# A change to a kernel

A Trainium2 kernel in raw Bass. Each change is traced through the code before it is run; then its result is given, and at the end why.

## The inputs

The reference program's inputs, by name, type and shape:

~~~text
x: float32 [16, 128, 128]
ctx_1024: float32 [16, 128, 128]
L0_attn_gamma1: float32 [128]
L0_attn_beta1: float32 [128]
L0_attn_wq: float32 [128, 16, 8]
L0_attn_wk: float32 [128, 16, 8]
L0_attn_wv: float32 [128, 16, 8]
L0_attn_wo: float32 [16, 8, 128]
L0_attn_w1: float32 [128, 512]
L0_attn_b1: float32 [512]
L0_attn_w2: float32 [512, 128]
L0_attn_b2: float32 [128]
L0_xattn_q_w: float32 [128, 128]
L0_xattn_q_b: float32 [128]
L0_xattn_kv_w: float32 [256, 128]
L0_xattn_kv_b: float32 [256]
L0_xattn_qn_w: float32 [8]
L0_xattn_qn_b: float32 [8]
L0_xattn_kn_w: float32 [8]
L0_xattn_kn_b: float32 [8]
L0_xattn_out_w: float32 [128, 128]
L0_xattn_out_b: float32 [128]
L0_ffn_W1: float32 [8, 128, 512]
L0_ffn_b1: float32 [8, 512]
L0_ffn_W2: float32 [8, 512, 128]
L0_ffn_b2: float32 [8, 128]
~~~

## The kernel

This version passes the check below. Parts that the changes do not touch are left out, as marked.

~~~python
from contextlib import ExitStack
import numpy as np
import concourse.bass as bass
from concourse import mybir
F32 = mybir.dt.float32
BF16 = mybir.dt.bfloat16
I32 = mybir.dt.int32
U32 = mybir.dt.uint32
ALU = mybir.AluOpType
ACT = mybir.ActivationFunctionType
AX = mybir.AxisListType
P = 128
B = 16
H = 16
HD = 8
GB = 4
G = B // GB
W = GB * P
NTOK = B * P
NF = 4
NE = 8
SLOTS = B + NE - 1
ROW = P + 4
STAB = 0.001
LN_EXP = "natural_log_exp_and_others"
NO_TOKEN = 65536.0
TERMS_K = (0, 0, 0, 1, 1, 2)
TERMS_Q = (0, 1, 2, 0, 1, 0)
KROWS = HD * len(TERMS_K)
AHEAD = 3
RING = 4
TILE = 32
HALF = 64
CONSTS = ("ident", "center", "mean8", "same_head", "rotate", "cos", "sin", "lower", "ones", "row0")
# ... lines 35 to 42 left out
    scale = HD ** -0.5
# ... lines 44 to 58 left out
def decoder_layer(nc, x, ctx_in, attn_w, w1, w2, col_params, row_params, xw, eW1, eb1, eW2, eb2, consts, ones_row,
                  out):
    packed_scr = [nc.dram_tensor(f"{n}_packed_scratch", (2, len(TERMS_K), P // 2, NTOK), BF16).ap() for n in "kq"]
    sorted_scr = nc.dram_tensor("sorted_scratch", (SLOTS * P, ROW), F32).ap()
    out_rows = out.rearrange("b s e -> (b s) e")
    with ExitStack() as ctx:
        def sb(name, shape, dt=F32):
            return ctx.enter_context(nc.sbuf_tensor(name, shape, dt))
        def sem(name):
            return ctx.enter_context(nc.semaphore(name))
        X = sb("X", [P, NTOK])
        N = sb("N", [P, NTOK])
        LNT = sb("LNT", [P, NTOK])
        QP = sb("QP", [P, NTOK])
        KP = sb("KP", [P, NTOK])
        V = sb("V", [P, NTOK])
        ADD = sb("ADD", [P, NTOK])
        CTX = sb("CTX", [P, NTOK])
        KVS = sb("KVS", [P, B, P + H + 4])
        PART = sb("PART", [P, 2, 3, W], BF16)
        QPK = sb("QPK", [P, H // 2, NTOK], BF16)
        KPK = sb("KPK", [P, H // 2, NTOK], BF16)
        EW1 = sb("EW1", [P, NE, NF * P])
        EW2 = sb("EW2", [P, NE, NF, P])
        VA = sb("VA", [P, B * H * (HD + 1) + TILE])
        VAUG = VA[:, 0:B * H * (HD + 1)].rearrange("p (b h d) -> p b h d", b=B, h=H)
        OT = V[:, 0:2 * W].rearrange("p (r w) -> p r w", r=2)
        EXPS = CTX[:, :].rearrange("p (r w) -> p r w", r=4)
        qpk_f = QPK[:, :, :].rearrange("p i t -> p (i t)").bitcast(F32)
        kpk_f = KPK[:, :, :].rearrange("p i t -> p (i t)").bitcast(F32)
        HT = qpk_f[:, 0:4096].rearrange("p (r c w) -> p r c w", r=2, c=NF)
        CTXT = qpk_f[:, 4096:6144]
        X2 = KVS[:, :, 0:ROW]
        XS = kpk_f[:, 0:SLOTS * ROW].rearrange("p (s r) -> p s r", s=SLOTS)
        XST = qpk_f[:, 0:SLOTS * P]
        HE = kpk_f[:, SLOTS * ROW:SLOTS * ROW + 2 * NF * P].rearrange("p (c t) -> p c t", c=2 * NF)
        C = sb("C", [P, len(CONSTS) * P + 64])
        K = {n: C[:, i * P:(i + 1) * P] for i, n in enumerate(CONSTS)}
        head_mask = C[:, len(CONSTS) * P:len(CONSTS) * P + H]
        expert_no = C[:, len(CONSTS) * P + 16:len(CONSTS) * P + 16 + NE]
        token_no = C[:, len(CONSTS) * P + 32:len(CONSTS) * P + 48]
        WA = sb("WA", [P, 4, P])
        WQ, WK, WV, WO = (WA[:, n, :] for n in range(4))
        W1 = sb("W1", [P, NF * P])
        W2 = sb("W2", [P, NF, P])
        XW = sb("XW", [P, 4, P])
        XWT = sb("XWT", [P, 4, P])
        cols = sb("cols", [P, 18])
        GAMMA, BETA, QB, KB, QNW, QNB, KNW, KNB = (cols[:, i:i + 1] for i in range(8))
        QBC, KBC = cols[:, 16:17], cols[:, 17:18]
        B1C = cols[:, 8:12]
        rows = sb("rows", [P, 3, P])
        EB1 = sb("EB1", [P, NE, NF])
        EB2 = LNT[:, NE * P:2 * NE * P].rearrange("p (e d) -> p e d", e=NE)
        EB2P = LNT[:, 0:NE * P].rearrange("p (e d) -> p e d", e=NE)
        st = sb("st", [P, B, 6])
        mv = sb("mv", [P, 4, B, 2])
        lnv = sb("lnv", [P, 4, B])
        rstd = sb("rstd", [P, 4, B])
        RD = sb("RD", [P, B, H])
        M = sb("M", [P, RING, H])
        NEGM = sb("NEGM", [H, RING, P], BF16)
# ... lines 121 to 123 left out
        OH = V[:, 0:P].rearrange("p (b e) -> p b e", e=NE)
# ... lines 125 to 130 left out
        XBS = ADD[:, 0:P]
        RES = ADD[:, P:3 * P].rearrange("p (a e) -> p a e", a=2)
        OUTN = ADD[:, 3 * P:4 * P]
        est = sb("est", [P, 6])
        emv = sb("emv", [P, 4])
        tok_f = sb("tok_f", [P, 2])
        tok_u = sb("tok_u", [P, 1], U32)
        ps = ctx.enter_context(nc.psum_tensor("ps", [P, 8, W], F32))
        def cs(g):
            return slice(g * W, (g + 1) * W)
        def blk(t, b):
            return t[:, b * P:(b + 1) * P]
        def rows_of(t, g):
            return t[:, cs(g)].rearrange("p (b e) -> p b e", b=GB)
        def bank_rows(bank):
            return ps[:, bank, :].rearrange("p (b e) -> p b e", b=GB)
# ... lines 147 to 191 left out
        s_sc = sem("s_sc"); s_exp = sem("s_exp"); s_pv = sem("s_pv")
# ... lines 193 to 201 left out
        s_eb2 = sem("s_eb2")
        s_h = sem("s_h"); s_ha = sem("s_ha"); s_hb = sem("s_hb"); s_ye = sem("s_ye")
        s_xb = sem("s_xb"); s_res = sem("s_res"); s_est = sem("s_est"); s_emv = sem("s_emv")
        s_elv = sem("s_elv"); s_ers = sem("s_ers"); s_outn = sem("s_outn")
# ... lines 206 to 208 left out
        def _(sp):
            xv = x.rearrange("b s e -> s b e")
            for g in range(G):
                sp.dma_start(rows_of(X, g), xv[:, g * GB:(g + 1) * GB, :]).then_inc(ld_x[g], 16)
            sp.dma_start(C[:, :], consts).then_inc(ld_const, 16)
            sp.dma_start(cols[:, 0:12], col_params).then_inc(ld_small, 16)
            sp.dma_start(WA[:, :, :], attn_w.rearrange("n e f -> e n f")).then_inc(ld_attn, 16)
            sp.dma_start(W1[:, :], w1).then_inc(ld_ffn, 16)
            sp.dma_start(W2[:, :, :], w2.rearrange("(c p) e -> p c e", p=P)).then_inc(ld_ffn, 16)
            sp.dma_start(rows[:, :, :], row_params[None, :, :].to_broadcast([P, 3, P])).then_inc(ld_rows, 16)
            sp.dma_start(CTX[:, :].rearrange("p (b e) -> p b e", b=B), ctx_in.rearrange("b s e -> s b e")).then_inc(ld_ctx, 16)
            sp.dma_start(XW[:, :, :], xw.rearrange("n o i -> o n i")).then_inc(ld_xw, 16)
            sp.dma_start(EB1[:, :, :], eb1).then_inc(ld_exp, 16)
            sp.dma_start(EW1[:, :, :], eW1.rearrange("e d f -> d e f")).then_inc(ld_exp, 16)
            sp.dma_start(EW2[:, :, :, :], eW2.rearrange("e (c p) d -> p e c d", p=P)).then_inc(ld_exp, 16)
            for r in (KROWS, HALF + KROWS):
                sp.dma_start(KPK[r:r + 1, :, :], ones_row).then_inc(ld_ones, 16)
            for t, (pack, terms) in enumerate(((KPK, TERMS_K), (QPK, TERMS_Q))):
                scr = packed_scr[t]
                for g in range(G):
                    for n in range(3):
                        sp.wait_ge((s_hi, s_mid, s_lo)[n][t], g + 1)
                        for m in [m for m, part in enumerate(terms) if part == n]:
                            sp.dma_start(scr[:, m, :, cs(g)], PART[:, g % 2, n, :]).then_inc(s_scr[t], 16)
                    sp.wait_ge(s_scr[t], 16 * len(terms) * (g + 1))
                    if t == 1 and g == 0:
                        sp.wait_ge(s_kc, G)
                        sp.wait_ge(s_v2, G)
                        sp.wait_ge(s_f2, G)
                    for r in range(2):
                        sp.dma_start(pack[HALF * r:HALF * r + KROWS, :, cs(g)],
                                     scr[r].rearrange("m (d i) s -> (m d) i s", d=HD)[:, :, cs(g)]).then_inc(s_pack[t][g], 16)
            sp.wait_ge(s_qc, G)
            sp.dma_start(EB2, eb2[None, :, :].to_broadcast([P, NE, P])).then_inc(ld_eb2, 16)
            for b in range(B):
                sp.wait_ge(s_negm, b + 1)
                sp.dma_start(QPK[KROWS:HALF + KROWS + 1:HALF, :, b * P:(b + 1) * P],
                             NEGM[:, b % RING, :]).then_inc(s_mrow[b % RING], 16)
            sp.wait_ge(s_sort, 16 * B)
            sp.wait_ge(s_sc, 4 * B)
            sp.dma_start(XS, sorted_scr.rearrange("(s p) r -> p s r", p=P)).then_inc(s_xs, 16)
        @block.tensor
        def _(pe):
            mm = nc.tensor.matmul
            def transposes(bank, src, g, done, k=GB):
                for j in range(k):
                    last = nc.tensor.transpose(ps[:, bank, j * P:(j + 1) * P], blk(src, g * GB + j), K["ident"])
                last.then_inc(done, 1)
            pe.wait_ge(ld_const, 16)
            def norm_T(n):
                for g in range(G):
                    pe.wait_ge(s_norm[n], g + 1)
                    if g >= 2:
                        pe.wait_ge(s_lnT[n], g - 1)
                    transposes(g % 2, N, g, s_nT[n])
            norm_T(0)
            pe.wait_ge(ld_attn, 16)
            for g in range(G):
                pe.wait_ge(s_lnT[0], g + 1)
                if g >= 2:
                    pe.wait_ge(s_qp, g - 1)
                mm(ps[:, 2 + g % 2, :], WQ, LNT[:, cs(g)], start=True, stop=True).then_inc(s_q, 1)
                if g >= 2:
                    pe.wait_ge(s_kp, g - 1)
# ... lines 273 to 319 left out
            def ffn1(g):
                pe.wait_ge(s_lnT[1], g + 1)
                for c in range(NF):
                    if g >= 1:
                        pe.wait_ge(s_g1, NF * (g - 1) + c + 1)
                    mm(ps[:, 4 + c, :], W1[:, c * P:(c + 1) * P], LNT[:, cs(g)], start=True, stop=True).then_inc(s_f1, 1)
            def ffn2(g):
                pe.wait_ge(s_g1, NF * (g + 1))
                if g == 0:
                    pe.wait_ge(s_add, G)
                if g >= 2:
                    pe.wait_ge(s_g2, g - 1)
                for j in range(GB):
                    o = ps[:, 2 + g % 2, j * P:(j + 1) * P]
                    for c in range(NF):
                        mm(o, HT[:, g % 2, c, j * P:(j + 1) * P], W2[:, c, :], start=(c == 0), stop=False)
                    last = mm(o, K["row0"], rows[:, 0, :], start=False, stop=True)
                last.then_inc(s_f2, 1)
# ... lines 338 to 346 left out
            pe.wait_ge(ld_small, 16)
            pe.wait_ge(s_g1, NF * G)
            for n, right in enumerate((K["center"], K["center"], K["ident"], K["ident"])):
                mm(ps[:, 7, n * P:(n + 1) * P], XW[:, n, :], right, start=True, stop=True)
            mm(ps[:, 6, 0:1], K["center"], QB, start=True, stop=True)
            mm(ps[:, 6, 1:2], K["center"], KB, start=True, stop=True).then_inc(s_prep, 1)
            pe.wait_ge(ld_ctx, 16)
            pe.wait_ge(s_lnT[1], G)
# ... lines 355 to 358 left out
            for g in range(G):
# ... lines 360 to 365 left out
                if g == 0:
                    pe.wait_ge(s_xwt, 2)
                mm(ps[:, 2 + g % 2, :], XWT[:, 1, :], CTXT[:, cs(g)], start=True, stop=True).then_inc(s_kc, 1)
                if g == 0:
                    pe.wait_ge(s_g1, NF * G)
                if g >= 2:
                    pe.wait_ge(s_vaug, g - 1)
# ... lines 373 to 376 left out
                if g >= 2:
                    pe.wait_ge(s_lv[0], g - 1)
                mm(ps[:, 6 + g % 2, :], K["mean8"], QP[:, cs(g)], start=True, stop=True).then_inc(s_var[0], 1)
            pe.wait_ge(s_cTs, G)
            norm_T(2)
            for g in range(G):
# ... lines 383 to 385 left out
                if g >= 2:
                    pe.wait_ge(s_n8[1], g - 1)
                mm(ps[:, 2 + g % 2, :], XWT[:, 0, :], LNT[:, cs(g)], start=True, stop=True).then_inc(s_qc, 1)
                pe.wait_ge(s_sq[1], g + 1)
                if g == 0:
                    pe.wait_ge(s_lv[0], G)
                if g >= 2:
                    pe.wait_ge(s_lv[1], g - 1)
                mm(ps[:, 6 + g % 2, :], K["mean8"], QP[:, cs(g)], start=True, stop=True).then_inc(s_var[1], 1)
            for g in range(G):
                pe.wait_ge(s_aff[1], g + 1)
                if g == 0:
                    pe.wait_ge(s_vaug, G)
                if g >= 2:
                    pe.wait_ge(s_t2, g - 1)
                mm(ps[:, 4 + g % 2, :], K["rotate"], V[:, cs(g)], start=True, stop=True).then_inc(s_rot, 1)
            def unit(u):
                b, r = divmod(u, 4)
                return b, r % 2, r // 2
# ... lines 405 to 418 left out
            def max_T(b):
                pe.wait_ge(s_max, 4 * (b + 1))
                if b == 0:
                    pe.wait_ge(s_lv[1], G)
                if b >= 1:
                    pe.wait_ge(s_negm, b)
                nc.tensor.transpose(ps[0:H, 7, 0:P], M[:, b % RING, :], K["ident"]).then_inc(s_mT, 1)
            def scores(u):
                b, par, half = unit(u)
# ... lines 428 to 436 left out
                for j in range(4):
                    last = mm(ps[:, 2 + u % 2, j * P:(j + 1) * P], KPK[HALF * par:HALF * par + KROWS + 1, 4 * half + j, t],
                              QPK[HALF * par:HALF * par + KROWS + 1, 4 * half + j, t], start=True, stop=True)
                last.then_inc(s_sc, 1)
            def times_v(u):
                b, par, half = unit(u)
                pe.wait_ge(s_exp, u + 1)
                if u % 4 == 0 and b >= 2:
                    pe.wait_ge(s_otc, b - 1)
                if u == 0:
                    pe.wait_ge(s_vaug, G)
                for j in range(4):
                    c = (b * H + 2 * (4 * half + j) + par) * (HD + 1)
                    last = mm(ps[TILE * (u % 4):TILE * (u % 4 + 1), 5 + b % 2, j * P:(j + 1) * P], VA[:, c:c + TILE],
                              EXPS[:, u % 4, j * P:(j + 1) * P], start=True, stop=True)
                last.then_inc(s_pv, 1)
            def results_T(b):
# ... lines 454 to 456 left out
                if b >= 1:
                    pe.wait_ge(s_on, b)
                if b >= GB and b % GB == 0:
                    pe.wait_ge(s_oTs, b // GB)
# ... lines 461 to 463 left out
                    last = nc.tensor.transpose(ps[:, 4, j * P:(j + 1) * P], OT[:, b % 2, j * P:(j + 1) * P], K["ident"])
                last.then_inc(s_otT, 1)
            def rows_T(g):
                pe.wait_ge(s_on, GB * (g + 1))
                transposes(4, KP, g, s_oT)
            def project(g):
                pe.wait_ge(s_oTs, g + 1)
                pe.wait_ge(s_on, min(GB * (g + 1) + 1, B))
                for j in range(GB):
                    last = mm(ps[:, 4, j * P:(j + 1) * P], blk(QP, g * GB + j), XWT[:, 3, :], start=True, stop=True)
                last.then_inc(s_pr, 1)
# ... lines 475 to 495 left out
            results_T(B - 1)
            rows_T(G - 1)
            project(G - 1)
            pe.wait_ge(s_oh, 1)
            pe.wait_ge(s_negm, B)
            oh = OH[:, :, :].rearrange("p b e -> p (b e)")
            mm(ps[:, 7, 0:P], K["lower"], oh, start=True, stop=True)
            mm(ps[:, 7, P:2 * P], K["ones"], oh, start=True, stop=True).then_inc(s_rank, 1)
            pe.wait_ge(s_xs, 16)
            pe.wait_ge(s_max, 4 * B)
            for n in range((SLOTS + 3) // 4):
                if n >= 2:
                    pe.wait_ge(s_xst, n - 1)
                k = min(4, SLOTS - 4 * n)
                for j in range(k):
                    last = nc.tensor.transpose(ps[:, n % 2, j * P:(j + 1) * P], XS[:, 4 * n + j, 0:P], K["ident"])
                last.then_inc(s_xsT, 1)
            pe.wait_ge(s_xst, (SLOTS + 3) // 4)
            pe.wait_ge(s_exp, 4 * B)
            pe.sem_inc(s_ye, 1)
            pe.wait_ge(ld_exp, 16 * 3)
            reg = [pe.value_load(cnti[0:1, 1, h:h + 1], min_val=0, max_val=SLOTS) for h in range(NE + 1)]
            for h in range(NE):
                with pe.Fori(reg[h], reg[h + 1]) as t:
                    pe.wait_ge(s_hb, t + 1)
                    pe.wait_ge(s_ha, t + 1)
                    for c in range(2 * NF):
                        e = (h + c // NF) % NE
                        last = mm(ps[:, c // NF, (c % NF) * P:(c % NF + 1) * P], EW1[:, e, (c % NF) * P:(c % NF + 1) * P],
                                  XST[:, bass.ds(t * P, P)], start=True, stop=True)
                    last.then_inc(s_h, 1)
                    pe.wait_ge(s_ha, t + 2)
                    pe.wait_ge(s_hb, t + 2)
                    pe.wait_ge(s_res, t + 1)
                    for c in range(2 * NF):
                        e = (h + c // NF) % NE
                        last = mm(ps[:, 2, 0:P], HE[:, c, :], EW2[:, e, c % NF, :], start=(c == 0), stop=(c == 2 * NF - 1))
                    last.then_inc(s_ye, 1)
        @block.scalar
        def _(act):
            A = nc.scalar.activation
            def inv_std(n, g, eps):
                act.wait_ge(s_mv[n], g + 1)
                b = slice(g * GB, (g + 1) * GB)
                A(lnv[:, n, b], mv[:, n, b, 1], ACT.Ln, bias=eps).then_inc(s_lnv[n], 1)
                act.wait_ge(s_lnv[n], g + 1)
                A(rstd[:, n, b], lnv[:, n, b], ACT.Exp, scale=-0.5).then_inc(s_rstd[n], 1)
            nc.scalar.preload_act_table_set(LN_EXP)
            for g in range(G):
                inv_std(0, g, 1e-6)
            def affine_T(n):
                for g in range(G):
                    act.wait_ge(s_nT[n], g + 1)
                    A(LNT[:, cs(g)], ps[:, g % 2, :], ACT.Identity, bias=BETA, scale=GAMMA).then_inc(s_lnT[n], 1)
            act.wait_ge(ld_small, 16)
            affine_T(0)
# ... lines 552 to 560 left out
            for g in range(G + 1):
                if g < G:
                    for c in range(NF):
                        act.wait_ge(s_f1, NF * g + c + 1)
                        if g >= 2 and c == 0:
                            act.wait_ge(s_f2, g - 1)
                        A(HT[:, g % 2, c, :], ps[:, 4 + c, :], ACT.Gelu, bias=B1C[:, c:c + 1]).then_inc(s_g1, 1)
                if g >= 1:
                    act.wait_ge(s_f2, g)
# ... lines 570 to 574 left out
            for g in range(G):
                act.wait_ge(s_cT, g + 1)
                nc.scalar.copy(CTXT[:, cs(g)], ps[:, g % 2, :]).then_inc(s_cTs, 1)
            def square(t, g, done_mm, bias):
                act.wait_ge(done_mm, g + 1)
                if t == 1:
                    act.wait_ge(s_lo[0], g + 1)
                A(QP[:, cs(g)], ps[:, 2 + g % 2, :], ACT.Square, bias=bias).then_inc(s_sq[t], 1)
            def head_inv_std(t, g):
                act.wait_ge(s_var[t], g + 1)
                A(KP[:, cs(g)], ps[:, 6 + g % 2, :], ACT.Ln, bias=1e-6).then_inc(s_lv[t], 1)
                act.wait_ge(s_lv[t], g + 1)
                A(KP[:, cs(g)], KP[:, cs(g)], ACT.Exp, scale=-0.5).then_inc(s_rs[t], 1)
            def parts(t, g, src, rest):
                act.wait_ge((s_aff[0], s_qh)[t], g + 1)
                if g >= 2:
                    act.wait_ge(s_scr[t], 16 * len(TERMS_K) * (g - 1))
                if t == 1 and g < 2:
                    act.wait_ge(s_scr[0], 16 * len(TERMS_K) * G)
                nc.scalar.copy(PART[:, g % 2, 0, :], src[:, cs(g)]).then_inc(s_hi[t], 1)
                act.wait_ge(s_r1[t], g + 1)
                nc.scalar.copy(PART[:, g % 2, 1, :], rest[:, cs(g)]).then_inc(s_mid[t], 1)
# ... lines 597 to 612 left out
            def negate_max(b):
                act.wait_ge(s_mT, b + 1)
                if b >= RING:
                    act.wait_ge(s_mrow[b % RING], 16 * (b // RING))
                A(NEGM[:, b % RING, :], ps[0:H, 7, 0:P], ACT.Copy, scale=-1.0).then_inc(s_negm, 1)
            for b in range(AHEAD):
                negate_max(b)
            def copy_oT(g):
                act.wait_ge(s_oT, g + 1)
                nc.scalar.copy(QP[:, cs(g)], ps[:, 4, :]).then_inc(s_oTs, 1)
            def inv_std_x2(g):
                act.wait_ge(s_y2, g + 1)
                b = slice(g * GB, (g + 1) * GB)
                A(lnv[:, 3, b], mv[:, 3, b, 1], ACT.Ln, bias=1e-5).then_inc(s_elv, 1)
                act.wait_ge(s_elv, g + 1)
                A(rstd[:, 3, b], lnv[:, 3, b], ACT.Exp, scale=-0.5).then_inc(s_ers, 1)
            for u in range(4 * B):
                b, r = divmod(u, 4)
                act.wait_ge(s_sc, u + 1)
                if u >= 4:
                    act.wait_ge(s_pv, u - 3)
                A(EXPS[:, u % 4, :], ps[:, 2 + u % 2, :], ACT.Exp).then_inc(s_exp, 1)
                if r == 0 and 1 <= b and b + AHEAD - 1 < B:
                    negate_max(b + AHEAD - 1)
                if r == 1 and b > GB and b % GB == 1:
                    copy_oT(b // GB - 1)
                if r == 1 and b > GB and b % GB == 3:
                    inv_std_x2(b // GB - 1)
            copy_oT(G - 1)
            inv_std_x2(G - 1)
            for n in range((SLOTS + 3) // 4):
                act.wait_ge(s_xsT, n + 1)
                k = min(4, SLOTS - 4 * n)
                nc.scalar.copy(XST[:, 4 * n * P:(4 * n + k) * P], ps[:, n % 2, 0:k * P]).then_inc(s_xst, 1)
            act.wait_ge(s_cnt, 1)
            nc.scalar.preload_act_table_set(LN_EXP)
            act.sem_inc(s_ha, 1)
            act.wait_ge(ld_exp, 16 * 3)
            reg = [act.value_load(cnti[0:1, 1, h:h + 1], min_val=0, max_val=SLOTS) for h in range(NE + 1)]
            for h in range(NE):
                with act.Fori(reg[h], reg[h + 1]) as t:
                    act.wait_ge(s_h, t + 1)
                    act.wait_ge(s_ye, t + 1)
                    for c in range(NF):
                        last = A(HE[:, c, :], ps[:, 0, c * P:(c + 1) * P], ACT.Relu, bias=EB1[:, h, c:c + 1])
                    last.then_inc(s_ha, 1)
                    act.wait_ge(s_emv, t + 1)
                    A(emv[:, 2:3], emv[:, 1:2], ACT.Ln, bias=1e-5).then_inc(s_elv, 1)
                    act.wait_ge(s_elv, t + G + 1)
                    A(emv[:, 3:4], emv[:, 2:3], ACT.Exp, scale=-0.5).then_inc(s_ers, 1)
        @block.vector
        def _(dve):
            ts, tt, stt = nc.vector.tensor_scalar, nc.vector.tensor_tensor, nc.vector.scalar_tensor_tensor
            n_st = [0]
            def mean_var(src, n, g, done):
                for j in range(GB):
                    b = g * GB + j
                    nc.vector.bn_stats(st[:, b, :], src(b)).then_inc(s_st, 1)
                    n_st[0] += 1
                for j in range(GB):
                    b = g * GB + j
                    dve.wait_ge(s_st, n_st[0] - GB + 1 + j)
                    last = nc.vector.bn_aggr(mv[:, n, b, :], st[:, b, :])
                last.then_inc(done, 1)
            def normalise(dst, src, n, g, ready, done):
                dve.wait_ge(ready, g + 1)
                for j in range(GB):
                    b = g * GB + j
                    last = ts(dst(b), src(b), mv[:, n, b, 0:1], rstd[:, n, b:b + 1], ALU.subtract, ALU.mult)
                last.then_inc(done, 1)
            for g in range(G):
# ... lines 684 to 687 left out
            for g in range(G):
                dve.wait_ge(s_q, g + 1)
                ts(QP[:, cs(g)], ps[:, 2 + g % 2, :], 0.0, STAB, ALU.max, ALU.add).then_inc(s_qp, 1)
                dve.wait_ge(s_kv, 2 * g + 1)
                ts(KP[:, cs(g)], ps[:, 4 + 2 * (g % 2), :], 0.0, STAB, ALU.max, ALU.add).then_inc(s_kp, 1)
            dve.wait_ge(ld_const, 16)
            for g in range(G):
# ... lines 695 to 697 left out
                tt(KVS[:, b, P:P + H], ps[:, 2 + g % 2, 0:GB][:, :, None].to_broadcast([P, GB, H]),
                   head_mask[:, None, :].to_broadcast([P, GB, H]), ALU.mult).then_inc(s_kvsm, 1)
            for g in range(G):
                dve.wait_ge(s_num, g + 1)
                for i in range(2):
                    o = ps[:, 4 + 2 * (g % 2) + i, :].rearrange("p (b e) -> p b e", b=2)
                    b = slice(g * GB + 2 * i, g * GB + 2 * i + 2)
                    nc.vector.reciprocal(RD[:, b, :], o[:, :, P:P + H]).then_inc(s_rd1, 1)
                for j in range(GB):
                    b = g * GB + j
# ... lines 708 to 712 left out
            for g in range(G):
                dve.wait_ge(s_ao, g + 1)
                tt(ADD[:, cs(g)], ps[:, 2 + g % 2, :], X[:, cs(g)], ALU.add).then_inc(s_add, 1)
                dve.wait_ge(s_add, g + 1)
                mean_var(lambda b: blk(ADD, b), 1, g, s_mv[1])
            for g in range(G):
                normalise(lambda b: blk(N, b), lambda b: blk(ADD, b), 1, g, s_rstd[1], s_norm[1])
            for g in range(G):
                dve.wait_ge(s_g2, g + 1)
                dve.wait_ge(s_2x, g + 1)
                tt(LNT[:, cs(g)], LNT[:, cs(g)], X[:, cs(g)], ALU.add).then_inc(s_y, 1)
                dve.wait_ge(s_y, g + 1)
                mean_var(lambda b: blk(LNT, b), 2, g, s_mv[2])
            def head_norm(t, g, bias):
                dve.wait_ge(s_rs[t], g + 1)
                stt(out=V[:, cs(g)], in0=ps[:, 2 + g % 2, :], scalar=bias, in1=KP[:, cs(g)],
                    op0=ALU.add, op1=ALU.mult).then_inc(s_n8[t], 1)
            dve.wait_ge(s_va1, 1)
            dve.wait_ge(ld_rows, 16)
# ... lines 732 to 744 left out
            for g in range(G):
                dve.wait_ge(s_rot, g + 1)
                tt(QP[:, cs(g)].rearrange("p (b s) -> p b s", b=GB), bank_rows(4 + g % 2),
                   K["sin"][:, None, :].to_broadcast([P, GB, P]), ALU.mult).then_inc(s_t2, 1)
                dve.wait_ge(s_t1, g + 1)
                dve.wait_ge(s_t2, g + 1)
                tt(ADD[:, cs(g)], ADD[:, cs(g)], QP[:, cs(g)], ALU.add).then_inc(s_qh, 1)
            def maxima(u):
                b, r = divmod(u, 4)
                par, half = r % 2, r // 2
                dve.wait_ge(s_sm, u + 1)
                if r == 0 and b >= RING:
                    dve.wait_ge(s_mT, b - RING + 1)
                c = par * 8 + half * 4
                nc.vector.tensor_reduce(M[:, b % RING, c:c + 4], bank_rows(u % 2), AX.X, ALU.max).then_inc(s_max, 1)
            def copy_results(b):
                dve.wait_ge(s_pv, 4 * (b + 1))
                if b >= 2:
                    dve.wait_ge(s_otT, b - 1)
                nc.vector.tensor_copy(OT[:, b % 2, :], ps[:, 5 + b % 2, :]).then_inc(s_otc, 1)
            def attention_rows(b):
                dve.wait_ge(s_otT, b + 1)
                o = ps[:, 4, :].rearrange("p (h d) -> p h d", h=H)
                nc.vector.reciprocal(RD[:, b, :], o[:, :, HD]).then_inc(s_rd2, 1)
                dve.wait_ge(s_rd2, b + 1)
                tt(blk(KP, b).rearrange("p (h d) -> p h d", d=HD), o[:, :, 0:HD],
                   RD[:, b, :][:, :, None].to_broadcast([P, H, HD]), ALU.mult).then_inc(s_on, 1)
            def add_x1(g):
                dve.wait_ge(s_pr, g + 1)
                dve.wait_ge(s_x1b, g + 1)
                tt(N[:, cs(g)], ps[:, 4, :], X[:, cs(g)], ALU.add).then_inc(s_y, 1)
                dve.wait_ge(s_y, G + g + 1)
                mean_var(lambda b: blk(N, b), 3, g, s_y2)
            def normalise_x2(g):
                if g == 0:
                    dve.wait_ge(s_x2id, 1)
                normalise(lambda b: X2[:, b, 0:P], lambda b: blk(N, b), 3, g, s_ers, s_x2)
# ... lines 782 to 801 left out
            def step(ins):
                steps[0] += 1
                ins.then_inc(s_rt, 1)
                dve.wait_ge(s_rt, steps[0])
            dve.wait_ge(s_x2, G)
            SUM, MAG, NEAR, UP, NEG, HH = (rt[:, i, :] for i in range(6))
# ... lines 808 to 824 left out
            for d in (1, 2, 4, 8):
                nc.vector.tensor_copy(tot[:, 1 - a, 0:d, :], tot[:, a, 0:d, :])
                step(tt(tot[:, 1 - a, d:B, :], tot[:, a, d:B, :], tot[:, a, 0:B - d, :], ALU.add))
                a = 1 - a
            step(ts(cnt[:, 0, :], tot[:, a, B - 1, :], P - 1.0, None, ALU.add))
            step(nc.vector.tensor_copy(cnti[:, 0, 0:NE], cnt[:, 0, :]))
            step(ts(cnti[:, 0, 0:NE], cnti[:, 0, 0:NE], 7, None, ALU.arith_shift_right))
            step(nc.vector.tensor_copy(cnt[:, 0, :], cnti[:, 0, 0:NE]))
            step(ts(cnt[:, 0, :], cnt[:, 0, :], 1.0, None, ALU.max))
            nc.vector.memset(starts[:, :, :], 0.0)
            step(nc.vector.tensor_copy(cnt[:, 1, :], cnt[:, 0, :]))
            c = 1
            for d in (1, 2, 4):
                nc.vector.tensor_copy(cnt[:, 3 - c, 0:d], cnt[:, c, 0:d])
                step(tt(cnt[:, 3 - c, d:NE], cnt[:, c, d:NE], cnt[:, c, 0:NE - d], ALU.add))
                c = 3 - c
            step(nc.vector.tensor_copy(starts[:, 0, 1:NE + 1], cnt[:, c, :]))
            nc.vector.tensor_copy(cnti[:, 1, :], starts[:, 0, :]).then_inc(s_cnt, 1)
            step(ts(starts[:, 1, :], starts[:, 0, :], float(P), None, ALU.mult))
            step(tt(rank[:, :, :], ps[:, 7, 0:P].rearrange("p (b e) -> p b e", e=NE),
                    starts[:, 1, 0:NE][:, None, :].to_broadcast([P, B, NE]), ALU.add))
            step(tt(rank[:, 1:B, :], rank[:, 1:B, :], tot[:, a, 0:B - 1, :], ALU.add))
            step(tt(rank[:, :, :], rank[:, :, :], OH[:, :, :], ALU.mult))
            step(nc.vector.tensor_reduce(HH, rank[:, :, :], AX.X, ALU.add))
            nc.vector.tensor_copy(posu[:, :], HH).then_inc(s_pos, 1)
            dve.wait_ge(ld_exp, 16 * 3)
            dve.wait_ge(s_cnt, 1)
            dve.sem_inc(s_hb, 1)
            dve.sem_inc(s_res, 1)
            reg = [dve.value_load(cnti[0:1, 1, h:h + 1], min_val=0, max_val=SLOTS) for h in range(NE + 1)]
            for h in range(NE):
                with dve.Fori(reg[h], reg[h + 1]) as t:
                    dve.wait_ge(s_h, t + 1)
                    dve.wait_ge(s_ye, t + 1)
                    for c in range(NF):
                        last = ts(HE[:, NF + c, :], ps[:, 1, c * P:(c + 1) * P], EB1[:, (h + 1) % NE, c:c + 1], 0.0, ALU.add, ALU.max)
                    last.then_inc(s_hb, 1)
                    dve.wait_ge(s_ye, t + 2)
                    dve.wait_ge(s_xb, t + 1)
                    stt(out=RES[:, 0, :], in0=ps[:, 2, 0:P], scalar=0.5, in1=XBS[:, :], op0=ALU.mult, op1=ALU.add).then_inc(s_res, 1)
                    dve.wait_ge(s_res, t + 2)
                    nc.vector.bn_stats(est[:, :], RES[:, 0, :]).then_inc(s_est, 1)
                    dve.wait_ge(s_cnt, 1)
                    dve.wait_ge(s_est, t + 1)
                    nc.vector.bn_aggr(emv[:, 0:2], est[:, :]).then_inc(s_emv, 1)
                    dve.wait_ge(s_ers, t + G + 1)
                    dve.wait_ge(s_out, t * 16 + 16)
                    ts(OUTN[:, :], RES[:, 0, :], emv[:, 0:1], emv[:, 3:4], ALU.subtract, ALU.mult).then_inc(s_outn, 1)
        @block.gpsimd
        def _(pool):
            ts, tt = nc.gpsimd.tensor_scalar, nc.gpsimd.tensor_tensor
            nc.gpsimd.memset(VA[:, :], 1.0).then_inc(s_va1, 1)
            nc.gpsimd.memset(fill[:, 0:P], 0.0).then_inc(s_fillm, 1)
            nc.gpsimd.memset(fill[:, P:ROW], NO_TOKEN).then_inc(s_fillm, 1)
            pool.wait_ge(s_fillm, 2)
            pool.dma_start(sorted_scr.rearrange("(s p) r -> p s r", p=P),
                           fill[:, None, :].to_broadcast([P, SLOTS, ROW])).then_inc(s_out, 16)
            for g in range(G):
                pool.wait_ge(s_add, g + 1)
                tt(X[:, cs(g)], X[:, cs(g)], ADD[:, cs(g)], ALU.add).then_inc(s_2x, 1)
            def low(t, g, src, rest):
                pool.wait_ge(s_hi[t], g + 1)
                tt(rest[:, cs(g)], src[:, cs(g)], PART[:, g % 2, 0, :], ALU.subtract).then_inc(s_r1[t], 1)
                pool.wait_ge(s_mid[t], g + 1)
                tt(PART[:, g % 2, 2, :], rest[:, cs(g)], PART[:, g % 2, 1, :], ALU.subtract).then_inc(s_lo[t], 1)
            for g in range(G):
                pool.wait_ge(s_n8[0], g + 1)
                ts(V[:, cs(g)], V[:, cs(g)], KNW, KNB, ALU.mult, ALU.add).then_inc(s_aff[0], 1)
                low(0, g, V, QP)
            for g in range(G):
                pool.wait_ge(s_norm[2], g + 1)
                tt(rows_of(X, g), rows_of(N, g), rows[:, 2, :][:, None, :].to_broadcast([P, GB, P]), ALU.add).then_inc(s_x1b, 1)
            for g in range(G):
                pool.wait_ge(s_n8[1], g + 1)
                ts(V[:, cs(g)], V[:, cs(g)], QNW, QNB, ALU.mult, ALU.add).then_inc(s_aff[1], 1)
                pool.wait_ge(s_aff[1], g + 1)
                tt(rows_of(ADD, g), rows_of(V, g), K["cos"][:, None, :].to_broadcast([P, GB, P]), ALU.mult).then_inc(s_t1, 1)
            for g in range(G):
                low(1, g, ADD, KP)
            pool.wait_ge(s_att, G)
            pool.wait_ge(s_num, G)
            nc.gpsimd.tensor_copy(X2[:, :, P:ROW], token_no[:, :, None].to_broadcast([P, B, ROW - P])).then_inc(s_x2id, 1)
            pool.wait_ge(ld_eb2, 16)
            pool.wait_ge(s_qc, G)
            tt(EB2P[:, 0:NE - 1, :], EB2[:, 0:NE - 1, :], EB2[:, 1:NE, :], ALU.add)
            tt(EB2P[:, NE - 1, :], EB2[:, NE - 1, :], EB2[:, 0, :], ALU.add).then_inc(s_eb2, 1)
            pool.wait_ge(s_eb2, 1)
            ts(EB2P[:, :, :], EB2P[:, :, :], 0.5, 1.0, ALU.mult, ALU.mult).then_inc(s_eb2, 1)
            pool.wait_ge(s_pos, 1)
            pool.wait_ge(s_x2, G)
            pool.wait_ge(s_out, 16)
            for b in range(B):
                pool.indirect_dma_start(sorted_scr, bass.IndirectOffsetOnAxis(ap=posu[:, b:b + 1], axis=0),
                                        X2[:, b, :], None).then_inc(s_sort, 16)
            pool.wait_ge(s_xs, 16)
            pool.wait_ge(s_cnt, 1)
            pool.wait_ge(s_eb2, 2)
            last_row = pool.to_reg(NTOK - 1)
            reg = [pool.value_load(cnti[0:1, 1, h:h + 1], min_val=0, max_val=SLOTS) for h in range(NE + 1)]
            for h in range(NE):
                with pool.Fori(reg[h], reg[h + 1]) as t:
                    pool.wait_ge(s_res, t + 1)
                    pool.wait_ge(s_h, t + 1)
                    tt(XBS[:, :], XS[:, bass.ds(t, 1), 0:P].rearrange("p a e -> p (a e)"), EB2P[:, h, :], ALU.add).then_inc(s_xb, 1)
                    pool.wait_ge(s_out, t * 16 + 16)
                    nc.gpsimd.tensor_copy(tok_u[:, :], XS[:, bass.ds(t, 1), P:P + 1].rearrange("p a e -> p (a e)")).then_inc(s_tok, 1)
                    pool.wait_ge(s_cnt, 1)
                    pool.wait_ge(s_tok, t + 1)
                    pool.wait_ge(s_outn, t + 1)
                    pool.indirect_dma_start(out_rows, bass.IndirectOffsetOnAxis(ap=tok_u[:, 0:1], axis=0),
                                            OUTN[:, :], None, bounds_check=last_row, oob_is_err=False).then_inc(s_out, 16)
            pool.wait_ge(s_cnt, 1)
            pool.wait_ge(s_out, reg[NE] * 16 + 16)
def kernel(**inputs):
    import numpy as _np
    import concourse.bacc as _bacc
    from concourse import mybir as _mybir
    from concourse.bass_utils import run_bass_kernel_spmd as _run
    nc = _bacc.Bacc("TRN2", target_bir_lowering=False, num_devices=1)
    arrays, args = {}, []
    a = {n: _np.ascontiguousarray(v) for n, v in inputs.items()}
    def give(name, v):
        arrays[name] = v = _np.ascontiguousarray(v)
        args.append(nc.dram_tensor(name, v.shape, _mybir.dt.from_np(v.dtype), kind="ExternalInput").ap())
    def per_unit(v):
        return _np.moveaxis(v.reshape(v.shape[:-1] + (NF, P)), -1, 0)
    def per_head(v):
        return _np.tile(_np.repeat(v, 8), 2)
    give("in_x_dram", a["x"])
    give("in_ctx_dram", a["ctx_1024"])
    give("in_attn_w_dram", _np.stack([a["L0_attn_wq"].reshape(P, P), a["L0_attn_wk"].reshape(P, P),
                                      a["L0_attn_wv"].reshape(P, P), a["L0_attn_wo"].reshape(P, P)]))
    give("in_w1_dram", a["L0_attn_w1"])
    give("in_w2_dram", a["L0_attn_w2"])
    kv_b = a["L0_xattn_kv_b"]
    give("in_col_params_dram", _np.stack(
        [a["L0_attn_gamma1"], a["L0_attn_beta1"], a["L0_xattn_q_b"], kv_b[:P]]
        + [per_head(a[f"L0_xattn_{n}"]) for n in ("qn_w", "qn_b", "kn_w", "kn_b")]
        + list(a["L0_attn_b1"].reshape(NF, P)), 1))
    give("in_row_params_dram", _np.stack([a["L0_attn_b2"], kv_b[P:], a["L0_xattn_out_b"]]))
    kv_w = a["L0_xattn_kv_w"]
    place = _np.arange(H)
    head = 8 * (place % 4 // 2) + 2 * (place // 4) + place % 2
    out_w = a["L0_xattn_out_w"].reshape(P, H, HD)[:, head].reshape(P, P)
    give("in_xw_dram", _np.stack([a["L0_xattn_q_w"], kv_w[:P], kv_w[P:], out_w]))
    give("in_eW1_dram", a["L0_ffn_W1"])
    give("in_eb1_dram", per_unit(a["L0_ffn_b1"]))
    give("in_eW2_dram", a["L0_ffn_W2"])
    give("in_eb2_dram", a["L0_ffn_b2"])
    give("in_constants_dram", constants())
    give("in_ones_dram", _np.ones((1, H // 2, NTOK), _mybir.dt.np(BF16)))
    args.append(nc.dram_tensor("out_0_dram", (B, P, P), F32, kind="ExternalOutput").ap())
    decoder_layer(nc, *args)
    r = _run(nc, [arrays], core_ids=[0])
    return r.results[0]["out_0_dram"]
~~~

## The check

Each version is built for the chip and then run in the instruction-level simulator with its race detector on. The run must end, and the outputs must be finite and agree with the reference within bounds. A version can fail by a data race, a semaphore race, a deadlock, NaN or inf, wrong values, a read of memory that it has not written, or a refusal by the build. The simulator fills memory that was never written with NaN and refuses most reads of bytes that still belong to an earlier tile.

## Change 1, to the kernel above

~~~diff
--- before.py
+++ after.py
@@ -89,9 +89,9 @@
         HT = qpk_f[:, 0:4096].rearrange("p (r c w) -> p r c w", r=2, c=NF)
         CTXT = qpk_f[:, 4096:6144]
         X2 = KVS[:, :, 0:ROW]
-        XS = kpk_f[:, 0:SLOTS * ROW].rearrange("p (s r) -> p s r", s=SLOTS)
+        XS = kpk_f[:, 0:(SLOTS + 1) * ROW].rearrange("p (s r) -> p s r", s=SLOTS + 1)
         XST = qpk_f[:, 0:SLOTS * P]
-        HE = kpk_f[:, SLOTS * ROW:SLOTS * ROW + 2 * NF * P].rearrange("p (c t) -> p c t", c=2 * NF)
+        HE = kpk_f[:, (SLOTS + 1) * ROW:(SLOTS + 1) * ROW + 2 * NF * P].rearrange("p (c t) -> p c t", c=2 * NF)
         C = sb("C", [P, len(CONSTS) * P + 64])
         K = {n: C[:, i * P:(i + 1) * P] for i, n in enumerate(CONSTS)}
         head_mask = C[:, len(CONSTS) * P:len(CONSTS) * P + H]
@@ -246,7 +246,7 @@
                              NEGM[:, b % RING, :]).then_inc(s_mrow[b % RING], 16)
             sp.wait_ge(s_sort, 16 * B)
             sp.wait_ge(s_sc, 4 * B)
-            sp.dma_start(XS, sorted_scr.rearrange("(s p) r -> p s r", p=P)).then_inc(s_xs, 16)
+            sp.dma_start(XS[:, 1:SLOTS + 1, :], sorted_scr.rearrange("(s p) r -> p s r", p=P)).then_inc(s_xs, 16)
         @block.tensor
         def _(pe):
             mm = nc.tensor.matmul
@@ -508,28 +508,27 @@
                     pe.wait_ge(s_xst, n - 1)
                 k = min(4, SLOTS - 4 * n)
                 for j in range(k):
-                    last = nc.tensor.transpose(ps[:, n % 2, j * P:(j + 1) * P], XS[:, 4 * n + j, 0:P], K["ident"])
+                    last = nc.tensor.transpose(ps[:, n % 2, j * P:(j + 1) * P], XS[:, 1 + 4 * n + j, 0:P], K["ident"])
                 last.then_inc(s_xsT, 1)
             pe.wait_ge(s_xst, (SLOTS + 3) // 4)
             pe.wait_ge(s_exp, 4 * B)
-            pe.sem_inc(s_ye, 1)
+            pe.wait_ge(s_on, B)
             pe.wait_ge(ld_exp, 16 * 3)
             reg = [pe.value_load(cnti[0:1, 1, h:h + 1], min_val=0, max_val=SLOTS) for h in range(NE + 1)]
             for h in range(NE):
                 with pe.Fori(reg[h], reg[h + 1]) as t:
-                    pe.wait_ge(s_hb, t + 1)
-                    pe.wait_ge(s_ha, t + 1)
                     for c in range(2 * NF):
                         e = (h + c // NF) % NE
-                        last = mm(ps[:, c // NF, (c % NF) * P:(c % NF + 1) * P], EW1[:, e, (c % NF) * P:(c % NF + 1) * P],
+                        last = mm(ps[:, c // 2, (c % 2) * P:(c % 2 + 1) * P], EW1[:, e, (c % NF) * P:(c % NF + 1) * P],
                                   XST[:, bass.ds(t * P, P)], start=True, stop=True)
-                    last.then_inc(s_h, 1)
-                    pe.wait_ge(s_ha, t + 2)
-                    pe.wait_ge(s_hb, t + 2)
+                        if c % 2 == 1:
+                            last.then_inc(s_h, 1)
                     pe.wait_ge(s_res, t + 1)
                     for c in range(2 * NF):
                         e = (h + c // NF) % NE
-                        last = mm(ps[:, 2, 0:P], HE[:, c, :], EW2[:, e, c % NF, :], start=(c == 0), stop=(c == 2 * NF - 1))
+                        if c % 2 == 0:
+                            pe.wait_ge(s_ha if c < NF else s_hb, t * 2 + c % NF // 2 + 1)
+                        last = mm(ps[:, 4, 0:P], HE[:, c, :], EW2[:, e, c % NF, :], start=(c == 0), stop=(c == 2 * NF - 1))
                     last.then_inc(s_ye, 1)
         @block.scalar
         def _(act):
@@ -646,20 +645,23 @@
                 nc.scalar.copy(XST[:, 4 * n * P:(4 * n + k) * P], ps[:, n % 2, 0:k * P]).then_inc(s_xst, 1)
             act.wait_ge(s_cnt, 1)
             nc.scalar.preload_act_table_set(LN_EXP)
-            act.sem_inc(s_ha, 1)
             act.wait_ge(ld_exp, 16 * 3)
             reg = [act.value_load(cnti[0:1, 1, h:h + 1], min_val=0, max_val=SLOTS) for h in range(NE + 1)]
+            def slot_inv_std(t):
+                act.wait_ge(s_emv, t + 1)
+                A(emv[:, 2:3], emv[:, 1:2], ACT.Ln, bias=1e-5).then_inc(s_elv, 1)
+                act.wait_ge(s_elv, t + G + 1)
+                A(emv[:, 3:4], emv[:, 2:3], ACT.Exp, scale=-0.5).then_inc(s_ers, 1)
             for h in range(NE):
                 with act.Fori(reg[h], reg[h + 1]) as t:
-                    act.wait_ge(s_h, t + 1)
-                    act.wait_ge(s_ye, t + 1)
-                    for c in range(NF):
-                        last = A(HE[:, c, :], ps[:, 0, c * P:(c + 1) * P], ACT.Relu, bias=EB1[:, h, c:c + 1])
-                    last.then_inc(s_ha, 1)
-                    act.wait_ge(s_emv, t + 1)
-                    A(emv[:, 2:3], emv[:, 1:2], ACT.Ln, bias=1e-5).then_inc(s_elv, 1)
-                    act.wait_ge(s_elv, t + G + 1)
-                    A(emv[:, 3:4], emv[:, 2:3], ACT.Exp, scale=-0.5).then_inc(s_ers, 1)
+                    for k in range(2):
+                        act.wait_ge(s_h, t * 4 + k + 1)
+                        for c in (2 * k, 2 * k + 1):
+                            last = A(HE[:, c, :], ps[:, k, (c % 2) * P:(c % 2 + 1) * P], ACT.Relu, bias=EB1[:, h, c:c + 1])
+                        last.then_inc(s_ha, 1)
+                        if k == 0:
+                            slot_inv_std(t)
+            slot_inv_std(reg[NE])
         @block.vector
         def _(dve):
             ts, tt, stt = nc.vector.tensor_scalar, nc.vector.tensor_tensor, nc.vector.scalar_tensor_tensor
@@ -849,27 +851,31 @@
             nc.vector.tensor_copy(posu[:, :], HH).then_inc(s_pos, 1)
             dve.wait_ge(ld_exp, 16 * 3)
             dve.wait_ge(s_cnt, 1)
-            dve.sem_inc(s_hb, 1)
-            dve.sem_inc(s_res, 1)
+            nc.vector.memset(RES[:, 0, :], 0.0).then_inc(s_res, 1)
+            nc.vector.memset(emv[:, :], 0.0).then_inc(s_emv, 1)
             reg = [dve.value_load(cnti[0:1, 1, h:h + 1], min_val=0, max_val=SLOTS) for h in range(NE + 1)]
+            def slot_norm(t):
+                dve.wait_ge(s_ers, t + G + 1)
+                dve.wait_ge(s_out, t * 16 + 16)
+                ts(OUTN[:, :], RES[:, 0, :], emv[:, 0:1], emv[:, 3:4], ALU.subtract, ALU.mult).then_inc(s_outn, 1)
             for h in range(NE):
                 with dve.Fori(reg[h], reg[h + 1]) as t:
-                    dve.wait_ge(s_h, t + 1)
+                    for k in range(2):
+                        dve.wait_ge(s_h, t * 4 + k + 3)
+                        for c in (2 * k, 2 * k + 1):
+                            last = ts(HE[:, NF + c, :], ps[:, 2 + k, (c % 2) * P:(c % 2 + 1) * P], EB1[:, (h + 1) % NE, c:c + 1], 0.0, ALU.add, ALU.max)
+                        last.then_inc(s_hb, 1)
+                    slot_norm(t)
                     dve.wait_ge(s_ye, t + 1)
-                    for c in range(NF):
-                        last = ts(HE[:, NF + c, :], ps[:, 1, c * P:(c + 1) * P], EB1[:, (h + 1) % NE, c:c + 1], 0.0, ALU.add, ALU.max)
-                    last.then_inc(s_hb, 1)
-                    dve.wait_ge(s_ye, t + 2)
                     dve.wait_ge(s_xb, t + 1)
-                    stt(out=RES[:, 0, :], in0=ps[:, 2, 0:P], scalar=0.5, in1=XBS[:, :], op0=ALU.mult, op1=ALU.add).then_inc(s_res, 1)
+                    dve.wait_ge(s_outn, t + 1)
+                    stt(out=RES[:, 0, :], in0=ps[:, 4, 0:P], scalar=0.5, in1=XBS[:, :], op0=ALU.mult, op1=ALU.add).then_inc(s_res, 1)
                     dve.wait_ge(s_res, t + 2)
                     nc.vector.bn_stats(est[:, :], RES[:, 0, :]).then_inc(s_est, 1)
                     dve.wait_ge(s_cnt, 1)
                     dve.wait_ge(s_est, t + 1)
                     nc.vector.bn_aggr(emv[:, 0:2], est[:, :]).then_inc(s_emv, 1)
-                    dve.wait_ge(s_ers, t + G + 1)
-                    dve.wait_ge(s_out, t * 16 + 16)
-                    ts(OUTN[:, :], RES[:, 0, :], emv[:, 0:1], emv[:, 3:4], ALU.subtract, ALU.mult).then_inc(s_outn, 1)
+            slot_norm(reg[NE])
         @block.gpsimd
         def _(pool):
             ts, tt = nc.gpsimd.tensor_scalar, nc.gpsimd.tensor_tensor
@@ -916,25 +922,30 @@
             for b in range(B):
                 pool.indirect_dma_start(sorted_scr, bass.IndirectOffsetOnAxis(ap=posu[:, b:b + 1], axis=0),
                                         X2[:, b, :], None).then_inc(s_sort, 16)
+            pool.wait_ge(s_sc, 4 * B)
+            nc.gpsimd.memset(XS[:, 0, P:ROW], NO_TOKEN).then_inc(s_eb2, 1)
             pool.wait_ge(s_xs, 16)
             pool.wait_ge(s_cnt, 1)
-            pool.wait_ge(s_eb2, 2)
+            pool.wait_ge(s_eb2, 3)
             last_row = pool.to_reg(NTOK - 1)
             reg = [pool.value_load(cnti[0:1, 1, h:h + 1], min_val=0, max_val=SLOTS) for h in range(NE + 1)]
+            def slot_out(t):
+                pool.wait_ge(s_out, t * 16 + 16)
+                nc.gpsimd.tensor_copy(tok_u[:, :], XS[:, bass.ds(t, 1), P:P + 1].rearrange("p a e -> p (a e)")).then_inc(s_tok, 1)
+                pool.wait_ge(s_cnt, 1)
+                pool.wait_ge(s_tok, t + 1)
+                pool.wait_ge(s_outn, t + 1)
+                pool.indirect_dma_start(out_rows, bass.IndirectOffsetOnAxis(ap=tok_u[:, 0:1], axis=0),
+                                        OUTN[:, :], None, bounds_check=last_row, oob_is_err=False).then_inc(s_out, 16)
             for h in range(NE):
                 with pool.Fori(reg[h], reg[h + 1]) as t:
                     pool.wait_ge(s_res, t + 1)
-                    pool.wait_ge(s_h, t + 1)
-                    tt(XBS[:, :], XS[:, bass.ds(t, 1), 0:P].rearrange("p a e -> p (a e)"), EB2P[:, h, :], ALU.add).then_inc(s_xb, 1)
-                    pool.wait_ge(s_out, t * 16 + 16)
-                    nc.gpsimd.tensor_copy(tok_u[:, :], XS[:, bass.ds(t, 1), P:P + 1].rearrange("p a e -> p (a e)")).then_inc(s_tok, 1)
-                    pool.wait_ge(s_cnt, 1)
-                    pool.wait_ge(s_tok, t + 1)
-                    pool.wait_ge(s_outn, t + 1)
-                    pool.indirect_dma_start(out_rows, bass.IndirectOffsetOnAxis(ap=tok_u[:, 0:1], axis=0),
-                                            OUTN[:, :], None, bounds_check=last_row, oob_is_err=False).then_inc(s_out, 16)
+                    tt(XBS[:, :], XS[:, bass.ds(t + 1, 1), 0:P].rearrange("p a e -> p (a e)"), EB2P[:, h, :], ALU.add).then_inc(s_xb, 1)
+                    slot_out(t)
+            pool.wait_ge(s_res, reg[NE] + 1)
+            slot_out(reg[NE])
             pool.wait_ge(s_cnt, 1)
-            pool.wait_ge(s_out, reg[NE] * 16 + 16)
+            pool.wait_ge(s_out, reg[NE] * 16 + 32)
 def kernel(**inputs):
     import numpy as _np
     import concourse.bacc as _bacc
~~~

### Trace

1. Hunks in order.
   - XS grows to SLOTS+1 = 24 slots, and HE moves up by one ROW inside `kpk_f`.
   - The SP load fills XS slots 1..23. The PE transposes read slot `1 + 4n + j`.
   - PE loop: the `s_ye` seed and the `s_ha`/`s_hb` gates at the top are removed, and `s_on >= B` is added. Layer 1 goes to banks 0..3 with four `s_h` per trip, and layer 2 goes to bank 4.
   - ACT: the `s_ha` seed is removed, Relu runs in pairs, and `slot_inv_std(t)` sits between the pairs with one extra call at the end.
   - DVE: the seeds become memsets of RES and emv. `slot_norm(t)` runs one trip late, with a tail call.
   - Pool: memset of XS slot 0 columns P:ROW, `s_eb2` 3, `slot_out(t)` one trip late, a tail call, and a final count of `reg*16+32`.

2. Space. KPK holds 8*2048 bf16 = 8192 fp32 per partition. XS takes 24*132 = 3168, and HE ends at 3168+1024 = 4192. XST is 23*128 = 2944 in `qpk_f`. The views fit and do not overlap each other.

3. Indices. Transposes: n=0 reads slots 1..4, n=3 reads 13..16, and n=5 has k=3 and reads 21..23. XST block t therefore holds sorted slot t, as before. `bass.ds(t + 1, 1)` reaches at most 23 for t=22. `XST[:, bass.ds(t * P, P)]` already needs t <= 22. The tail index `reg[NE]` is at most 23, inside a dimension of 24.

4. Is XS slot 0 read unwritten? Its columns 0:P are never read, because XBS uses t+1. Column P is read at t=0 by `tensor_copy(tok_u...)`. The memset writes it, and `pool.wait_ge(s_eb2, 3)` follows the three increments: one from the second `tt`, one from `ts`, one from the memset. The memset waits `s_sc >= 64`, so the last KPK-reading scores matmul is finished. SP uses the same threshold before loading the other slots. The bodies of `scores_for_max` and part of `scores` are left out. The two writes cover disjoint slots.

5. PE, trip t. c=0,1 write bank 0; c=2,3 bank 1; c=4,5 bank 2; c=6,7 bank 3. Each odd c raises `s_h`, giving 4t+1..4t+4. ACT waits 4t+1 and 4t+2, and reads banks 0 and 1 into HE 0..3. DVE waits 4t+3 and 4t+4, and reads banks 2 and 3 into HE 4..7 with `EB1[:, (h + 1) % NE, ...]`. Weights, biases and halves agree.

6. With the top gates gone, can PE overwrite banks 0..3 while they are read? Before trip t+1 the layer-2 loop of trip t has waited `s_ha` 2t+1 at c=0 and 2t+2 at c=2, then `s_hb` 2t+1 at c=4 and 2t+2 at c=6. At t=0 these are 1, 2, 1, 2; at t=22 they are 45 and 46. All four reads have finished, so the gates are replaced.

7. First trip, previous bank owners. Banks 0 and 1 were last read by ACT copies, covered by `s_xst >= 6`, and by the maxima, covered by `s_max >= 64`. Banks 2 and 3 were last read by Exp, covered by `s_exp >= 64`. Bank 4 was last read by attention rows, copy_oT and `add_x1(3)`. `s_on >= B` covers the first. `project(3)` had waited `s_oTs`. `add_x1` waits its own `s_y` before DVE can reach the RES memset whose `s_res` PE awaits. Bank 7 is not touched. No bank is shared by two engines at once.

8. HE reuse. ACT no longer waits `s_ye`. Its write of HE 0,1 in trip t follows `s_h >= 4t+1`, raised by a matmul issued after all layer-2 matmuls of trip t-1. The Trainium skill's TensorE page says MATMULs start and complete in program order, so those reads are over. DVE additionally waited `s_ye >= t` in trip t-1.

9. Bank 4. PE trip t waits `s_res >= t+1`. The memset gives 1 and the `stt` of trip t-1 gives t+1. The `stt` waits `s_ye >= t+1`, and the count now starts at zero. With the seed removed, every threshold dropped by one, and no `s_ye` wait remains on ACT.

10. Do the new memsets hit live bytes? RES is `ADD[:, P:2P]`. The last earlier ADD readers are the ACT and Pool splits of queries. Their `s_hi`/`s_mid`/`s_lo` precede the scratch DMAs, the packs, the score maxima and then DVE's waits. The routing buffers at lines 125 to 130 are left out, so an alias with RES cannot be settled here. `emv` is its own tensor. In `slot_norm(0)`, RES and emv are read after `s_ers >= 5`. ACT raises that only after `s_emv >= 1`, and the emv memset follows the RES memset on a FIFO engine. Both same-engine read-after-write pairs are covered.

11. Is the dummy finite? emv is 0, Ln(1e-5) is finite, Exp gives about 316, and (0-0)*316 = 0. Pool then scatters OUTN with token 65536 against bound 2047 and `oob_is_err=False`, so every row is skipped. `s_out` goes from 16 to 32.

12. Pipeline counts.
    - DVE trip t writes `s_emv` = t+2. ACT trip t+1 waits t+2, and the tail waits R+1, which the trip R-1 aggregate supplies.
    - `s_elv` and `s_ers` begin at G=4; call t waits t+5.
    - `slot_norm(t)` waits `s_out >= 16t+16`, the fill plus t scatters, so OUTN is free. `tok_u` has the same wait.
    - `slot_out(t)` uses XS[t], which is sorted slot t-1, with the OUTN of trip t-1: matched.
    - R+1 scatters plus the fill make 16R+32, the final wait.

13. Overwrites across the lag. ACT writes emv 2 and 3 only after `s_emv >= t+1`, which follows `s_outn >= t`. `bn_aggr` follows `slot_norm(t)` and the explicit `dve.wait_ge(s_outn, t + 1)`, and ACT's Ln is covered by `s_ers`. RES is rewritten after the same wait. `est` is free because `s_ers` implies the prior aggregate. Pool rewrites XBS after `s_res >= t+1`, so the dropped `s_h` wait guarded nothing else.

14. Deadlock? In trip t, DVE raises both `s_hb` before `slot_norm(t)`. `slot_norm(t)` needs ACT's pair, which needs only `s_emv` from trip t-1, and scatter t-1, which needs `s_outn` = t. PE needs `s_ha`, `s_hb` and `s_res >= t+1`, all reachable. Pool raises `s_xb` before it waits for `s_outn`. No cycle forms at t=0, in the middle or in the tail.

15. Other operands. Pool touches SBUF only. Each semaphore in the loop is raised by one engine, apart from DMA completion on `s_out`, which is serialised. Relu, Ln and Exp remain in the loaded set family. In bank 4 only one accumulation group is open. Waits on `reg[NE] + 1` have the form of the existing `reg[NE] * 16 + 16`.

16. Weighing. Nothing printed breaks. The riskiest new access is ACT's early write of HE, closed by `act.wait_ge(s_h, t * 4 + k + 1)` together with matmul order. Next is the RES memset, closed as far as the printed aliases go. The forecast is a pass, with residual doubt over the hidden routing aliases and register handling in the tails.

Verdict before the run: it passes the check (chance of passing: 84 in 100).

### Result

The version passed the check.

## Why change 1 passed

A near version failed with a data race:

~~~text
RaceCondition: Single-core race (core 0)
WRITE(ADD) without proper synchronization with prior op READ(ADD) which is DVE instruction #438, but this WRITE is only synchronized with DVE instructions through #437.
[cut]
~~~

From that version to this one:

~~~diff
--- before.py
+++ after.py
@@ -869,4 +869,5 @@
                     dve.wait_ge(s_ye, t + 1)
                     dve.wait_ge(s_xb, t + 1)
+                    dve.wait_ge(s_outn, t + 1)
                     stt(out=RES[:, 0, :], in0=ps[:, 4, 0:P], scalar=0.5, in1=XBS[:, :], op0=ALU.mult, op1=ALU.add).then_inc(s_res, 1)
                     dve.wait_ge(s_res, t + 2)
~~~

The easiest place to break was the rewrite of `RES[:, 0, :]` by the `stt`. `slot_norm(t)` now sits directly before it in the same trip, and its `ts` reads `RES[:, 0, :]`, which lies in ADD.

The other waits before the `stt` do not cover that read. `s_ye >= t + 1` follows the PE's waits on `s_hb`, so it reaches only the last HE `ts` before `slot_norm(t)`. Pool raises `s_xb` to t + 1 before its `slot_out(t)` waits for `s_outn >= t + 1`, so that wait proves only `s_outn >= t`. `dve.wait_ge(s_outn, t + 1)` waits for the read itself.

The near version lacks just this line. Its message has a WRITE(ADD) unordered with READ(ADD) by DVE instruction #438, synchronised only through #437. Likely #438 is the `slot_norm` `ts`, #437 the last HE `ts` and the write the `stt`. The rule comes from the message: the checker wants synchronisation even between two DVE instructions when the later one writes bytes that the earlier one reads.

In the old kernel the `ts` ended the trip. Pool waited for its `s_outn` before raising the next `s_xb`, which guarded the next `stt`. Whether the missing wait would hurt a chip was not run; the Trainium skill's VectorE page measures same-engine read-after-write, not this write-after-read.

The trace in hindsight. The forecast was right. Step 13 decided it: it quotes `dve.wait_ge(s_outn, t + 1)` and says RES is rewritten after that wait. Step 16 ranked ACT's HE write and the RES memset as riskiest instead; the near run points at the `stt`.

Step 10: "RES is `ADD[:, P:2P]`" is false. RES is `ADD[:, P:3 * P]`; only `RES[:, 0, :]` is P:2P.
Step 1: "the seeds become memsets of RES and emv" is loose. The RES memset replaces the `s_res` seed, the `s_hb` seed is dropped, and the emv memset raises `s_emv`, which had no seed.
Step 14: "needs only `s_emv` from trip t-1" is false. ACT's queue first waits `s_h >= 4t + 1` for the k=0 Relu pair, and at t=0 the `s_emv` count comes from the memset. No cycle follows.

Step 10 left routing aliases open and step 4 rested partly on left-out score bodies; the pass settles both for the simulator. Step 15 closed the `reg[NE] + 1` waits by likeness to an existing form; the pass settles that too.

To carry over. When a loop is pipelined by moving a read of a buffer to just before its rewrite on the same engine, check that some wait before the rewrite covers that read in the same trip, since a cross-engine wait that covered it one trip later may now prove one count too few.
